# A change to a kernel

A Trainium2 kernel in raw Bass. Each change is traced through the code before it is run; then its result is given, and at the end why.

## The inputs

From the reference program:

~~~python
kernel_name = 'mk_gps_d1_gnn_r8_e2f42a'
~~~

The reference program's inputs, by name, type and shape:

~~~text
x: float32 [6250, 256]
src: int32 [200000]
dst: int32 [200000]
L0_gnn_W0: float32 [256, 256]
L0_gnn_b0: float32 [256]
L0_gnn_g0: float32 [256]
L0_gnn_beta0: float32 [256]
L0_gnn_W1: float32 [256, 256]
L0_gnn_b1: float32 [256]
L0_gnn_g1: float32 [256]
L0_gnn_beta1: float32 [256]
L0_mix_w_qkv: float32 [1536, 256]
L0_mix_w_out: float32 [256, 512]
L0_mix_b_out: float32 [256]
L0_ffn_Wr: float32 [256, 8]
L0_ffn_br: float32 [8]
L0_ffn_W1: float32 [8, 256, 512]
L0_ffn_b1: float32 [8, 512]
L0_ffn_W2: float32 [8, 512, 256]
L0_ffn_b2: float32 [8, 256]
L0_ffn_gamma: float32 [256]
L0_ffn_beta: float32 [256]
~~~

## The kernel

This version passes the check below. Parts that the changes do not touch are left out, as marked.

~~~python
from contextlib import ExitStack
import concourse.bass as bass
from concourse import mybir
F32 = mybir.dt.float32
F16 = mybir.dt.float16
BF16 = mybir.dt.bfloat16
I32 = mybir.dt.int32
U16 = mybir.dt.uint16
ALU = mybir.AluOpType
ACT = mybir.ActivationFunctionType
AX = mybir.AxisListType
P = 128
N = 6250
E = 200000
D = 256
DC = D // P
NT = 50
# ... lines 18 to 20 left out
NP = NT // 2
# ... lines 22 to 25 left out
NE, F = 8, 512
FJ = 2 * F // P
EPS = 1e-5
X_SCALE = 2048.0
CAP = float(-(-N * 5 // (4 * NE)))
LG_W = 11
W = 1 << LG_W
# ... lines 33 to 45 left out
HALF = NT // 2
# ... lines 47 to 70 left out
def loaded(nc, ap, engine, most):
    return nc.values_load_multi_w_load_instructions(
        ap, engines=(engine,), min_val=1, max_val=most,
# ... lines 74 to 80 stand in the diff
PIECE_AT = {PB[q] // 4 - (31 if q < len(PB) - 2 else 88): q for q in range(1, len(PB) - 1)}
# ... lines 82 to 100 left out
        self.eng, self.sem, self.n, self.at = eng, sem, 0, 0
    def link(self, ins):
        ins.then_inc(self.sem, 1)
        self.n += 1
        self.eng.wait_ge(self.sem, self.at + self.n)
        if not isinstance(self.at, int):
            self.eng.nop(nofuse=True)
# ... lines 108 to 130 left out
def gps_layer(nc, x, src, dst, w0, b0, g0, be0, w1, b1, g1, be1, wq, wkv, wo, bo,
              wr, br, fw1, fb1, fw2, fb2, ga, be, out):
    ctx = ExitStack()
    with ctx:
        def sb(name, shape, dt=F32):
            return ctx.enter_context(nc.sbuf_tensor(name, shape, dt))
        def sem(name):
            return ctx.enter_context(nc.semaphore(name))
# ... lines 139 to 146 left out
        xn = sb("xn", [P, NT * D])
        tabs = sb("tabs", [P, NT * XW // 2])
        ringf = sb("ring", [P, NT * P])
        big = sb("big", [P, 4096])
        xT = [sb(f"xT{b}", [P, 2 * D]) for b in range(2)]
# ... lines 152 to 158 left out
        uinv = sb("uinv", [P, NT])
        small = sb("small", [P, 320])
        msc = sb("mix_small", [P, 320])
        ident = sb("ident", [P, P])
        ones = sb("ones", [P, P])
        ones_b = sb("ones_b", [P, P], BF16)
        valid = sb("valid", [P, 1])
        eps_c = sb("eps_c", [P, 1])
        scale_c = sb("scale_c", [P, 2])
        unscale_c = sb("unscale_c", [P, 2])
# ... lines 169 to 172 left out
        fsc = sb("product_scales", [P, 16])
        zsc = sb("z_scales", [P, 2])
# ... lines 175 to 222 left out
        wq_s = tabs[:, 4096:5120]
# ... lines 224 to 230 stand in the diff
        fw_part = [outer[:, 6656 + n * 2048:6656 + (n + 1) * 2048] for n in range(3)]
        fw_max = small[:, 286:294]
        g_s = big[:, 0:512]
        gw = [big[:, 512:1024], big[:, 1024:1536]]
# ... lines 235 to 240 left out
        hp = ringf[:, 0:2048].bitcast(F16).rearrange("p (s h c) -> p s h c", s=4, h=2)
# ... lines 242 to 249 stand in the diff
        slab = [ringf[:, n * 1600:(n + 1) * 1600].bitcast(F16).rearrange("p (c r) -> p c r", r=P) for n in range(4)]
        slab_a = [outer[:, n * 1600:(n + 1) * 1600].bitcast(F16).rearrange("p (c r) -> p c r", r=P) for n in range(4)]
# ... lines 252 to 255 left out
        ps = ctx.enter_context(nc.psum_tensor("banks", [P, 4096], F32))
        bank = [ps[:, n * 512:(n + 1) * 512] for n in range(8)]
# ... lines 258 to 276 left out
        def two(ap):
            return ap.rearrange("p (t d) -> p t d", t=2)
        def both(ap):
            return ap.unsqueeze(1).to_broadcast([P, 2, D])
        def tile(buf, t, n=1):
            return buf[:, bass.ds(t * D, n * D)]
        s_edges, s_w, s_wmix = sem("edges_in"), sem("weights_in"), sem("mix_weights_in")
# ... lines 284 to 300 left out
        s_sc = sem("table_scales")
        s_sq1, s_rs1, s_nmr, s_nrm = sem("ln1_var"), sem("ln1_std"), sem("ln1_scale"), sem("ln1_done")
        s_hi = sem("table1_high")
        s_lo = [sem("table0_low"), sem("table1_low")]
        s_tab = [sem("table0_written"), sem("table1_written")]
        s_hrow = [sem("heavy_rows0"), sem("heavy_rows1")]
        s_wc = sem("kv_weights_centred")
        s_mtp, s_mxT, s_kvp, s_kvc, s_kvq, s_kvr, s_kvs, s_kn, s_dots = (
            sem("mix_transposed"), sem("mix_xT"), sem("kv_product"), sem("kv_copied"), sem("kv_squares"),
            sem("kv_var"), sem("kv_std"), sem("k_scaled"), sem("dots_added"))
        s_dd, s_mp, s_mc, s_gp, s_gc = (sem("dots_diag"), sem("m_product"), sem("m_copied"),
# ... lines 312 to 314 left out
        s_slab = [[sem(f"slab{l}_slot{n}_in") for n in range(4)] for l in range(2)]
# ... lines 316 to 326 stand in the diff
        s_gb = [sem(f"h{l}_affine") for l in range(2)]
# ... lines 328 to 333 left out
        s_wmax, s_wred, s_rowmax, s_scrow, s_scall = ([sem(f"weights{n}_in") for n in range(3)], sem("weights_reduced"), sem("maxima_in_rows"),
# ... lines 335 to 356 left out
        def _(sp):
            sp.dma_start(e_src, src).then_inc(s_edges, 16)
            sp.dma_start(e_dst, dst).then_inc(s_edges, 16)
            for n in range(5):
                w = NT // 5 * P
# ... lines 362 to 371 stand in the diff
            sp.dma_start(borow, bo).then_inc(s_w, 16)
            sp.dma_start(wr_s[:, :].rearrange("p (c e) -> p c e", c=DC), wr.rearrange("(c p) e -> p c e", p=P)).then_inc(s_w, 16)
            sp.dma_start(br_s[:, :], br).then_inc(s_w, 16)
            sp.wait_ge(s_zt, 1)
            sp.dma_start(rests.rearrange("(b p) c -> p b c", p=P), zero_t.unsqueeze(1).to_broadcast([P, RB, P])).then_inc(s_zeroed, 16)
# ... lines 377 to 510 left out
        def _(pool):
# ... lines 512 to 549 left out
            def affine(l, p):
                pool.wait_ge(s_nr[l], p + 1)
                pool.nop(nofuse=True)
                pool.tensor_tensor(two(tile(xn, p * 2, 2)), two(tile(xn, p * 2, 2)), both(gvec[l][1]),
                                   op=ALU.add).then_inc(s_gb[l], 1)
            def heavy_rows(l):
# ... lines 556 to 563 stand in the diff
                pool.wait_ge(s_xf, p + 1)
                pool.nop(nofuse=True)
                if isinstance(p, int) and p == 0:
                    pool.tensor_copy(mean_acc, tile(xn, 0, 2)).then_inc(s_macc, 1)
# ... lines 568 to 590 left out
        def _(act):
            act.wait_ge(s_const, CONSTS)
            def norm(t):
                act.activation(tile(xn, t), tile(xs, t), ACT.Identity, bias=nmr[:, t:t + 1], scale=rstd[:, t:t + 1]).then_inc(s_nrm, 1)
            def mix_xT(t):
                act.wait_ge(s_mtp, t + 1)
                if t >= 2:
# ... lines 598 to 603 stand in the diff
# ... lines 604 to 624 left out
            def window(w):
# ... lines 626 to 629 left out
# ... lines 630 to 635 stand in the diff
# ... lines 636 to 639 left out
            act.activation(rstd[:, :], var_all, ACT.Sqrt, bias=eps_c[:, :]).then_inc(s_rs1, 1)
# ... lines 641 to 685 left out
# ... lines 686 to 703 stand in the diff
                act.activation(std_of(n, b), var_of(n, b), ACT.Sqrt, bias=eps_c[:, :]).then_inc(s_std[n], 1)
            def silu(l, p):
                act.wait_ge(s_gb[l], p + 1)
                act.nop(nofuse=True)
                act.activation(tile(xn, p * 2, 2), tile(xn, p * 2, 2), ACT.Silu).then_inc(s_y[l], 1)
            def xfT(p):
                act.wait_ge(s_ft, p + 1)
                act.activation(xfp[:, p * 2:p * 2 + 2, 0:D], two(bank[XF_BANKS[p % 3]]), ACT.Copy, scale=X_SCALE).then_inc(s_fc, 1)
# ... lines 712 to 719 stand in the diff
# ... lines 720 to 723 left out
# ... lines 724 to 734 stand in the diff
# ... lines 735 to 737 left out
                    for n in range(*XF_LOWS[3]):
# ... lines 739 to 746 stand in the diff
# ... lines 747 to 794 left out
        def _(pe):
            mm = pe.matmul
            PARTS = ((0, 0), (0, 1), (1, 0))
            pe.wait_ge(s_const, CONSTS)
            def turn(keys):
                for h in range(2):
                    for c in range(h * 8, h * 8 + 8):
                        m = pe.transpose(ps[:, c * P:(c + 1) * P], keys[:, c * P:(c + 1) * P], ident[:, :])
                    yield m
# ... lines 804 to 810 stand in the diff
            def kv_product(t):
                pe.wait_ge(s_mxT, t + 1)
                if t >= 1:
                    pe.wait_ge(s_kvc, t)
                for h in range(2):
                    for c in range(DC):
# ... lines 817 to 822 stand in the diff
# ... lines 823 to 832 left out
            def window(w):
                if WINDOWS[w] == 0:
# ... lines 835 to 845 stand in the diff
                window(w)
            for n in range(ROUNDS):
                pe.wait_ge(s_rows, n + 1)
                for m in turn(sort[home[n]]):
                    m.then_inc(s_turned, 1)
                window(ROW_WINDOWS + n)
            pe.wait_ge(s_first, 1)
            pe.wait_ge(s_mxT, NT)
            mm(bank[6][:, 0:1], shift, chunk_end[:, CH:CH + 1], start=True, stop=True).then_inc(s_firstp, 1)
            dots_to(NT)
            mm(bank[7], zeros[:, 0:P], zeros, start=False, stop=True).then_inc(s_dots, 1)
# ... lines 857 to 883 left out
            def transposes(stage_b, out_bank):
                for q in range(2 * DC):
                    m = pe.transpose(out_bank[:, q * P:(q + 1) * P], stage_b[:, q * P:(q + 1) * P], ident[:, :])
                return m
# ... lines 888 to 904 left out
            def run_turn(n):
# ... lines 906 to 913 left out
                elif n == 2:
                    m = pe.transpose(bank[7][0:1, 0:P], h_a[:, W - 1:W], ident[:, :])
# ... lines 916 to 943 stand in the diff
                for c in range(DC):
                    mm(bank[6][:, q * D:(q + 1) * D], xT[p % 2][:, (q * DC + c) * P:(q * DC + c + 1) * P],
                       g_s[:, c * D:(c + 1) * D], start=c == 0, stop=False)
                mm(bank[6][:, q * D:(q + 1) * D], ones[0:1, :], borow, start=False, stop=True).then_inc(s_op, 1)
# ... lines 948 to 965 left out
            for n in range(NG):
# ... lines 967 to 990 left out
                if n == M_AT + 12:
# ... lines 992 to 999 stand in the diff
# ... lines 1000 to 1005 left out
            def columns(l, p, b, q, cbs):
                o = bank[(b if l == 0 else 1 - b) * 2 + q]
                for cb in cbs:
                    a = slab[(q if l == 0 else 1 - q) * 2 + cb // HALF][:, cb % HALF, :]
                    if l == 0:
                        mm(o[:, 0:D + 1], a, xtab[l][:, cb, D:2 * D + 1], start=cb == 0, stop=False)
                        m = mm(o[:, 0:D], a, xtab[l][:, cb, 0:D], start=False, stop=cb == NT - 1)
                    else:
                        m = mm(o, a, xtab[l][:, cb, 0:2 * D], start=cb == 0, stop=cb == NT - 1)
                return m
            def slab_in(l, p, q, h):
                pe.wait_ge(s_slab[l][(q if l == 0 else 1 - q) * 2 + h], (p + 1) * 16 * (h + 1))
            def agg_free(l, p, q):
                if not isinstance(p, int) or p >= (2 if l else 4):
                    pe.wait_ge(s_z[l], (p - 2) * 2 + q + 1)
            def dense(l, p, b, q, h):
                if h == 0:
# ... lines 1023 to 1056 stand in the diff
                    for b in range(2):
# ... lines 1058 to 1060 left out
            for t in range(4):
# ... lines 1062 to 1091 stand in the diff
            for h in range(2):
                slab_in(1, 0, 1, h)
                columns(1, 0, 0, 1, range(h * HALF, (HALF, 46)[h]))
            pe.wait_ge(s_lo[1], NP)
            for q in range(2):
                columns(1, 0, 0, q, range(46, HEAVY))
# ... lines 1098 to 1105 stand in the diff
                pe.wait_ge(s_xf, p + 1)
                if p >= 3:
                    pe.wait_ge(s_fl, p - 2)
                transposes(xn[:, p * 2 * D:(p + 1) * 2 * D], bank[XF_BANKS[p % 3]]).then_inc(s_ft, 1)
# ... lines 1110 to 1130 stand in the diff
            pe.wait_ge(s_mrow, 1)
# ... lines 1132 to 1183 left out
        def _(dve):
# ... lines 1185 to 1271 left out
            def x_scales():
                dve.wait_ge(s_rs1, 1)
# ... lines 1274 to 1280 stand in the diff
                dve.tensor_tensor(wg, wg, small[:, 0:32].unsqueeze(2).to_broadcast([P, 32, DH]), op=ALU.add).then_inc(s_wc, 1)
                dve.memset(zeros, 0.0).then_inc(s_wc, 1)
# ... lines 1283 to 1490 left out
            def weights_max(n):
# ... lines 1492 to 1494 left out
                else:
                    part, to = fw_part[n % 3][:, 0:NE * F // P], small[:, 46:47]
                dve.tensor_reduce(to, part, axis=AX.X, op=ALU.max, apply_absolute_value=True).then_inc(s_wred, 1)
            def scale_rows(mx, to, back):
                link(dve.tensor_scalar(mx, mx, 2.0 ** -30, 2.0 ** 60, op0=ALU.max, op1=ALU.min))
                mxi = mx.bitcast(I32)
                link(dve.tensor_scalar(mxi, mxi, 0x7F800000, None, op0=ALU.bitwise_and))
                link(dve.tensor_scalar(to.bitcast(I32), mxi, -1.0, float(268 << 23), op0=ALU.mult, op1=ALU.add))
# ... lines 1503 to 1535 stand in the diff
                link(dve.tensor_scalar(small[:, 40:41], small[:, 40:41], 2.0 ** -60, 2.0 ** 60, op0=ALU.max, op1=ALU.min))
# ... lines 1537 to 1577 stand in the diff
                dve.scalar_tensor_tensor(xtab[0][:, p * 2:p * 2 + 2, D:2 * D], rows, scale_c[:, 0:1],
                                         xtab[0][:, p * 2:p * 2 + 2, 0:D], op0=ALU.mult, op1=ALU.subtract).then_inc(s_lo[0], 1)
            def beside_steps(n):
# ... lines 1581 to 1589 left out
                if n == M_AT + 17:
# ... lines 1591 to 1598 stand in the diff
# ... lines 1599 to 1617 left out
            def table_low(l, p):
                dve.wait_ge(s_hi, p + 1)
# ... lines 1620 to 1625 stand in the diff
            dve.wait_ge(s_cell, G)
            def z_tile(l, p, b, q):
                t = p * 2 + q
                was_ahead = l == 0 and isinstance(p, int) and p < 2
                if was_ahead:
# ... lines 1631 to 1640 stand in the diff
                if l == 0:
# ... lines 1642 to 1657 stand in the diff
# ... lines 1658 to 1661 left out
            def scaled(l, p, b):
# ... lines 1663 to 1665 left out
                for q in range(2):
                    t = p * 2 + q
                    ins = dve.scalar_tensor_tensor(tile(xn, t), tile(xn, t), std_of(l, b)[:, q:q + 1], gvec[l][0],
# ... lines 1669 to 1675 stand in the diff
# ... lines 1676 to 1696 left out
            def xfT_low(p):
                dve.wait_ge(s_fc, p + 1)
                dve.scalar_tensor_tensor(xfp[:, p * 2:p * 2 + 2, D:2 * D], two(bank[XF_BANKS[p % 3]]), X_SCALE,
# ... lines 1700 to 1715 stand in the diff
                scaled(1, q, 0)
                dve.wait_ge(s_nr[1], q + 1)
                dve.tensor_tensor(two(tile(xn, q * 2, 2)), two(tile(xn, q * 2, 2)), both(gvec[1][1]), op=ALU.add).then_inc(s_gb[1], 1)
# ... lines 1719 to 1726 left out
            for l in range(2):
                if l == 1:
                    link(dve.tensor_scalar(small[:, 0:NT], uinv[:, :], unscale_c[:, 1:2], None, op0=ALU.mult))
# ... lines 1730 to 1739 stand in the diff
# ... lines 1740 to 1742 left out
# ... lines 1743 to 1758 stand in the diff
                with dve.Fori(looped, (NP - 1) // 2) as i:
# ... lines 1760 to 1764 left out
                if l == 1:
# ... lines 1766 to 1772 stand in the diff
# ... lines 1773 to 1891 left out
    rows = np.zeros((NT * P, D), a["x"].dtype)
# ... lines 1893 to 1912 left out
~~~

## The check

Each version is built for the chip and then run in the instruction-level simulator with its race detector on. The run must end, and the outputs must be finite and agree with the reference within bounds. A version can fail by a data race, a semaphore race, a deadlock, NaN or inf, wrong values, a read of memory that it has not written, or a refusal by the build. The simulator fills memory that was never written with NaN and refuses most reads of bytes that still belong to an earlier tile.

## Change 1, to the kernel above

~~~diff
--- before.py
+++ after.py
@@ -74,7 +74,7 @@
         skip_runtime_bounds_check_because="one plus a cell's number, or a count of steps: both from the staircase")[1]
 def windows_before(w):
     return sum(n > 0 for n in WINDOWS[:w])
-M_AT, HEAVY_AT, SCALES_AT = 2, 26, 132
+M_AT, HEAVY_AT, SCALES_AT = 2, 26, 126
 OUT_AT = {**{140 + 8 * i: i for i in range(10)}, **{260 + 8 * i: 10 + i for i in range(11)},
           **{388 + 8 * i: 21 + i for i in range(4)}}
 TABLE_AT = {142 + 11 * i: i for i in range(NP)}
@@ -224,7 +224,6 @@
         wo_s = tabs[:, 5120:6144]
         kv = [tabs[:, 6144 + n * 1024:6144 + (n + 1) * 1024] for n in range(4)]
         kv_sq = [tabs[:, 0:1024], tabs[:, 1024:2048], ringf[:, 4096:5120], ringf[:, 5120:6144]]
-        kv_of = kv[0]
         m_s = tabs[:, 10240:11264]
         dots_s = tabs[:, 11264:11776]
         zeros = tabs[:, 11776:12288]
@@ -242,8 +241,10 @@
         gab, beb = fvec[:, 0:D], fvec[:, D:2 * D]
         brow = [big[:, 2560:2816], big[:, 2816:3072]]
         b2two = xT[0][:, :]
-        gwp = [w.bitcast(F16).rearrange("p (h c) -> p h c", h=2) for w in gw]
-        bparts = [brow[l].bitcast(BF16) for l in range(2)]
+        gwp = gw[1].bitcast(F16).rearrange("p (h c) -> p h c", h=2)
+        bparts = brow[1].bitcast(BF16)
+        gwt = big[:, 3328:3840].bitcast(F16).rearrange("p (h c) -> p h c", h=2)
+        bpart = [big[:, n * P:(n + 1) * P].bitcast(BF16) for n in range(3)]
         borow, b2row = big[0:1, 3072:3328], b2two[:, 0:D]
         stage = [big[:, 3328:3840], big[:, 0:512]]
         xTs = [t[:, :].bitcast(F16).rearrange("p (h c) -> p h c", h=2) for t in xT]
@@ -316,11 +317,9 @@
         s_half = [sem(f"slab{l}_used") for l in range(2)]
         s_back = sem("residual_back")
         s_z = [sem(f"z{l}") for l in range(2)]
-        s_zt_ = [sem(f"z{l}_transposed") for l in range(2)]
-        s_zl = [sem(f"zT{l}_low") for l in range(2)]
-        s_zc = [sem(f"zT{l}_copied") for l in range(2)]
-        s_h = [sem(f"h{l}_product") for l in range(2)]
-        s_hc = [sem(f"h{l}_copied") for l in range(2)]
+        s_yp, s_yc, s_bias = sem("first_product"), sem("first_product_copied"), sem("first_bias_added")
+        s_zt_, s_zl, s_zc = sem("z_transposed"), sem("zT_low"), sem("zT_copied")
+        s_h, s_hc = sem("h_product"), sem("h_copied")
         s_var = [sem("h0_var"), sem("h1_var"), sem("residual_var")]
         s_std = [sem("h0_std"), sem("h1_std"), sem("residual_std")]
         s_nr = [sem(f"h{l}_normalised") for l in range(2)]
@@ -362,10 +361,12 @@
                 sp.dma_start(xs[:, n * 2560:(n + 1) * 2560].rearrange("p (t d) -> p t d", d=D),
                              x[n * w:(n + 1) * w, :].rearrange("(t p) d -> p t d", p=P)).then_inc(s_x, 16)
             sp.dma_start(wkv_s.rearrange("p (c e) -> p c e", c=DC), wkv.rearrange("(c p) e -> p c e", p=P)).then_inc(s_wmix, 16)
+            sp.dma_start(gw[0].rearrange("p (c e) -> p c e", c=DC), w0.rearrange("(c p) e -> p c e", p=P)).then_inc(s_wmix, 16)
             sp.dma_start(wq_s.rearrange("p (c e) -> p c e", c=PAIRS), wq.rearrange("(c p) e -> p c e", p=P)).then_inc(s_wmix, 16)
             sp.dma_start(wo_s.rearrange("p (c e) -> p c e", c=PAIRS), wo.rearrange("(c p) e -> p c e", p=P)).then_inc(s_wmix, 16)
             for l, (w, g, b, r) in enumerate(((w0, g0, be0, b0), (w1, g1, be1, b1))):
-                sp.dma_start(gw[l].rearrange("p (c e) -> p c e", c=DC), w.rearrange("(c p) e -> p c e", p=P)).then_inc(s_w, 16)
+                if l == 1:
+                    sp.dma_start(gw[l].rearrange("p (c e) -> p c e", c=DC), w.rearrange("(c p) e -> p c e", p=P)).then_inc(s_w, 16)
                 sp.dma_start(gvec[l][0], g.to_broadcast([P, D])).then_inc(s_w, 16)
                 sp.dma_start(gvec[l][1], b.to_broadcast([P, D])).then_inc(s_w, 16)
                 sp.dma_start(brow[l], r.to_broadcast([P, D])).then_inc(s_w, 16)
@@ -556,8 +557,16 @@
                 pool.wait_ge(s_tab[l], NP * 16)
                 pool.indirect_dma_start(xtab[l][:, HEAVY, 0:2 * D], None, table[l],
                                         bass.IndirectOffsetOnAxis(ap=h_node, axis=0)).then_inc(s_hrow[l], 16)
+            def bias(p):
+                pool.tensor_tensor(two(tile(xn, p * 2, 2)), two(tile(xn, p * 2, 2)), both(brow[0]), op=ALU.add).then_inc(s_bias, 1)
             heavy_rows(0)
-            with pool.Fori(0, NP) as p:
+            pool.wait_ge(s_lo[0], NP)
+            for p in range(4):
+                bias(p)
+            with pool.Fori(0, NP - 4) as p:
+                affine(0, p)
+                bias(p + 4)
+            for p in range(NP - 4, NP):
                 affine(0, p)
             heavy_rows(1)
             def sum_rows(p):
@@ -598,6 +607,9 @@
                     act.wait_ge(s_kvp, t - 1)
                     act.wait_ge(s_xts[t % 2], t // 2 * 16)
                 act.activation(xT[t % 2][:, 0:D], bank[6][:, 0:D], ACT.Copy).then_inc(s_mxT, 1)
+            def first_rows(t):
+                act.wait_ge(s_yp, t + 1)
+                act.activation(tile(xn, t), bank[6][:, D:2 * D], ACT.Copy).then_inc(s_yc, 1)
             def kv_copies(t):
                 act.wait_ge(s_kvp, t + 1)
                 if t >= 4:
@@ -630,6 +642,7 @@
                 for t in range(WSTART[w], WSTART[w + 1]):
                     if t == 0:
                         mix_xT(0)
+                    first_rows(t)
                     kv_copies(t)
                     if t + 1 < NT:
                         mix_xT(t + 1)
@@ -686,18 +699,16 @@
             def table_high(l, p):
                 act.activation(xtab[l][:, bass.ds(p * 2, 2), 0:D], two(tile(xn, p * 2, 2)), ACT.Copy,
                                scale=scale_c[:, l:l + 1]).then_inc(s_hi, 1)
-            def zT(l, p, b):
-                act.wait_ge(s_zt_[l], p + 1)
+            def zT(p, b):
+                act.wait_ge(s_zt_, p + 1)
                 if not isinstance(p, int) or p >= 2:
-                    act.wait_ge(s_h[l], p - 1)
-                elif l == 1:
-                    act.wait_ge(s_h[0], NP)
+                    act.wait_ge(s_h, p - 1)
                 act.nop(nofuse=True)
-                act.activation(xTs[b][:, 0, :], bank[4 + b], ACT.Copy, scale=zsc[:, l:l + 1]).then_inc(s_zc[l], 1)
-            def h_rows(l, p, b):
-                act.wait_ge(s_h[l], p + 1)
+                act.activation(xTs[b][:, 0, :], bank[4 + b], ACT.Copy, scale=zsc[:, 1:2]).then_inc(s_zc, 1)
+            def h_rows(p, b):
+                act.wait_ge(s_h, p + 1)
                 act.nop(nofuse=True)
-                act.activation(tile(xn, p * 2, 2), bank[6 + b], ACT.Copy, scale=fsc[:, 12 + l:13 + l]).then_inc(s_hc[l], 1)
+                act.activation(tile(xn, p * 2, 2), bank[6 + b], ACT.Copy, scale=fsc[:, 13:14]).then_inc(s_hc, 1)
             def deviations(n, p, b):
                 act.wait_ge(s_var[n], p + 1)
                 act.nop(nofuse=True)
@@ -712,8 +723,6 @@
             for n in range(2):
                 act.wait_ge(s_spill[n], sum(p % 2 == n for p in range(NP)) * 16)
             def first_layer(p, b):
-                zT(0, p, b)
-                h_rows(0, p, b)
                 deviations(0, p, b)
                 silu(0, p)
                 act.wait_ge(s_y[0], p + 1)
@@ -724,11 +733,11 @@
             act.dma_start(res.rearrange("p (t d) -> p t d", d=D), spill.rearrange("(t p) d -> p t d", p=P)).then_inc(s_back, 16)
             def second_layer(p, b):
                 if isinstance(p, int) and p == NP - 1:
-                    zT(1, p, b)
+                    zT(p, b)
                     deviations(2, p - 1, 1 - b)
                     for n in range(*XF_LOWS[0]):
                         xfT(n)
-                    h_rows(1, p, b)
+                    h_rows(p, b)
                     deviations(1, p, b)
                     for n in range(*XF_LOWS[1]):
                         xfT(n)
@@ -739,8 +748,8 @@
                         xfT(n)
                     deviations(2, p, b)
                     return
-                zT(1, p, b)
-                h_rows(1, p, b)
+                zT(p, b)
+                h_rows(p, b)
                 deviations(1, p, b)
                 silu(1, p)
                 if not isinstance(p, int) or p < NP - 2:
@@ -804,7 +813,7 @@
             def mix_transposes(t):
                 pe.wait_ge(s_nrm, t + 1)
                 if t >= 1:
-                    pe.wait_ge(s_mxT, t)
+                    pe.wait_ge(s_yc, t)
                 for c in range(DC):
                     m = pe.transpose(bank[6][:, c * P:(c + 1) * P], xn[:, t * D + c * P:t * D + (c + 1) * P], ident[:, :])
                 m.then_inc(s_mtp, 1)
@@ -817,6 +826,12 @@
                         m = mm(bank[4 + h], xT[t % 2][:, c * P:(c + 1) * P],
                                wkv_s[:, c * 1024 + h * 512:c * 1024 + (h + 1) * 512], start=c == 0, stop=c == DC - 1)
                 m.then_inc(s_kvp, 1)
+            def first_product(t):
+                pe.wait_ge(s_mxT, t + 1)
+                for c in range(DC):
+                    m = mm(bank[6][:, D:2 * D], xT[t % 2][:, c * P:(c + 1) * P], gw[0][:, c * D:(c + 1) * D],
+                           start=c == 0, stop=c == DC - 1)
+                m.then_inc(s_yp, 1)
             def dots(t):
                 pe.wait_ge(s_kn, t + 1)
                 b = kv[t % 4]
@@ -835,11 +850,12 @@
                     return
                 for t in range(WSTART[w], WSTART[w + 1]):
                     dots_to(t - 4)
+                    first_product(t)
                     kv_product(t)
                     if t + 1 < NT:
                         mix_transposes(t + 1)
                 dots_to(WSTART[w])
-            pe.wait_ge(s_wc, 2)
+            pe.wait_ge(s_wc, 3)
             mm(bank[7], zeros[:, 0:P], zeros, start=True, stop=False)
             mix_transposes(0)
             for w in range(ROW_WINDOWS):
@@ -916,28 +932,28 @@
                 else:
                     m = pe.transpose(bank[7][:, 0:1], r_end[:, 0:P], ident[0:1, 0:1])
                 m.then_inc(s_runt, 1)
-            def weight_scales():
-                pe.wait_ge(s_wred, 1)
-                for n in range(2):
-                    m = mm(bank[7][0:1, n * P:(n + 1) * P], small[:, 47 + n:48 + n], ident[:, :], start=True, stop=True)
-                m.then_inc(s_rowmax, 1)
+            def first_scale(n):
+                if n == 0:
+                    pe.wait_ge(s_wred, 1)
+                    mm(bank[7][0:1, 0:P], small[:, 48:49], ident[:, :], start=True, stop=True).then_inc(s_rowmax, 1)
+                    return
                 pe.wait_ge(s_scrow, 1)
-                mm(bank[5][:, 0:2], ones[0:1, :], fsc[0:1, 3:5], start=True, stop=True)
-                mm(bank[5][:, 2:4], ones[0:1, :], fsc[0:1, 8:10], start=True, stop=True).then_inc(s_scall, 1)
-            def expert_maxima():
+                mm(bank[7][:, 256:257], ones[0:1, :], fsc[0:1, 4:5], start=True, stop=True)
+                mm(bank[7][:, 257:258], ones[0:1, :], fsc[0:1, 9:10], start=True, stop=True).then_inc(s_scall, 1)
+            def weight_maxima():
                 pe.wait_ge(s_wred, 11)
-                for n in range(3):
+                for n in range(4):
                     m = mm(bank[7][0:1, n * P:(n + 1) * P], small[:, 44 + n:45 + n], ident[:, :], start=True, stop=True)
                 m.then_inc(s_rowmax, 1)
-            def expert_scales():
+            def weight_scales():
                 pe.wait_ge(s_scrow, 2)
-                mm(bank[7][:, 384:387], ones[0:1, :], fsc[0:1, 0:3], start=True, stop=True)
-                mm(bank[7][:, 387:390], ones[0:1, :], fsc[0:1, 5:8], start=True, stop=True).then_inc(s_scall, 1)
+                mm(bank[7][:, 384:388], ones[0:1, :], fsc[0:1, 0:4], start=True, stop=True)
+                mm(bank[7][:, 388:392], ones[0:1, :], fsc[0:1, 5:9], start=True, stop=True).then_inc(s_scall, 1)
             def out_product(p, q):
                 if q == 0:
                     if p == 0:
-                        pe.wait_ge(s_sc, 3)
-                        pe.wait_ge(s_w, 16 * 11)
+                        pe.wait_ge(s_gc, 1)
+                        pe.wait_ge(s_w, 16 * 10)
                     else:
                         pe.wait_ge(s_oa, p)
                     pe.wait_ge(s_xtin[p % 2], 16 * (p // 2 + 1))
@@ -992,8 +1008,8 @@
                     g_products()
                 if n in (HEAVY_AT + 1, HEAVY_AT + 7, HEAVY_AT + 13, HEAVY_AT + 19):
                     run_turn((n - HEAVY_AT) // 6)
-                if n == SCALES_AT - 1:
-                    weight_scales()
+                if n in (SCALES_AT + 1, SCALES_AT + 7):
+                    first_scale((n - SCALES_AT) // 6)
                 for m_ahead, (k, cb) in enumerate(AHEAD):
                     if ahead_group(m_ahead) == n:
                         ahead(k, cb)
@@ -1023,34 +1039,36 @@
                     agg_free(l, p, q)
                 slab_in(l, p, q, h)
                 columns(l, p, b, q, range(h * HALF, (h + 1) * HALF)).then_inc(s_half[l], 1)
-            def z_transposes(l, p, b):
-                pe.wait_ge(s_z[l], p * 2 + 2)
+            def z_transposes(p, b):
+                pe.wait_ge(s_z[1], p * 2 + 2)
                 if not isinstance(p, int) or p >= 2:
-                    pe.wait_ge(s_zl[l], p - 1)
-                transposes(stage[b], bank[4 + b]).then_inc(s_zt_[l], 1)
-            def product(l, p, b):
-                pe.wait_ge(s_zl[l], p + 1)
+                    pe.wait_ge(s_zl, p - 1)
+                transposes(stage[b], bank[4 + b]).then_inc(s_zt_, 1)
+            def product(p, b):
+                pe.wait_ge(s_zl, p + 1)
                 if not isinstance(p, int) or p >= 2:
-                    pe.wait_ge(s_hc[l], p - 1)
-                mm(bank[6 + b], ones_b[0:3, :], bparts[l][0:3, :], start=True, stop=False)
+                    pe.wait_ge(s_hc, p - 1)
+                mm(bank[6 + b], ones_b[0:3, :], bparts[0:3, :], start=True, stop=False)
                 for q in range(2):
                     for c in range(DC):
                         for x, w in PARTS:
                             m = mm(bank[6 + b][:, q * D:(q + 1) * D], xTs[b][:, x, (q * DC + c) * P:(q * DC + c + 1) * P],
-                                   gwp[l][:, w, c * D:(c + 1) * D], start=False, stop=q == 1 and c == DC - 1 and x == 1)
-                m.then_inc(s_h[l], 1)
+                                   gwp[:, w, c * D:(c + 1) * D], start=False, stop=q == 1 and c == DC - 1 and x == 1)
+                m.then_inc(s_h, 1)
             def pair(l, p, b):
                 dense(l, p, b, 0, 0)
                 dense(l, p, b, 0, 1)
-                z_transposes(l, p - 1, 1 - b)
+                if l == 1:
+                    z_transposes(p - 1, 1 - b)
                 first = l == 0 and isinstance(p, int) and p == 5
                 if first:
-                    pe.wait_ge(s_hc[0], 4)
-                    expert_maxima()
+                    pe.wait_ge(s_z[0], 4)
+                    weight_maxima()
                 dense(l, p, b, 1, 0)
                 if first:
-                    expert_scales()
-                product(l, p - 1, 1 - b)
+                    weight_scales()
+                if l == 1:
+                    product(p - 1, 1 - b)
                 dense(l, p, b, 1, 1)
             def middle(l, first):
                 with pe.Fori(first, (NP - 1) // 2) as i:
@@ -1062,30 +1080,19 @@
                 mm(bank[4 + t][:, 0:D + 1], rest_a[t], xtab[0][:, HEAVY, D:2 * D + 1], start=False, stop=False, skip_group_check=True)
                 mm(bank[4 + t][:, 0:D], rest_a[t], xtab[0][:, HEAVY, 0:D], start=False, stop=True, skip_group_check=True).then_inc(s_ahead, 1)
             dense(0, 2, 0, 0, 1)
-            z_transposes(0, 0, 0)
             dense(0, 2, 0, 1, 0)
-            pe.wait_ge(s_z[0], 4)
-            product(0, 0, 0)
-            z_transposes(0, 1, 1)
             dense(0, 2, 0, 1, 1)
-            product(0, 1, 1)
             for p in range(3, 6):
                 pair(0, p, p % 2)
             middle(0, 3)
             dense(0, NP - 1, 0, 0, 0)
             dense(0, NP - 1, 0, 0, 1)
-            z_transposes(0, NP - 2, 1)
             pe.wait_ge(s_z[0], 2 * NP - 2)
             pe.wait_ge(s_lo[1], NP - 5)
             slab_in(1, 0, 0, 0)
-            columns(1, 0, 0, 0, range(0, 12))
-            product(0, NP - 2, 1)
-            columns(1, 0, 0, 0, range(12, 16))
-            z_transposes(0, NP - 1, 0)
-            columns(1, 0, 0, 0, range(16, HALF))
+            columns(1, 0, 0, 0, range(0, HALF))
             slab_in(1, 0, 0, 1)
             columns(1, 0, 0, 0, range(HALF, 30))
-            product(0, NP - 1, 0)
             for cb in range(30, 46, 2):
                 pe.wait_ge(s_lo[1], cb // 2 + 1)
                 columns(1, 0, 0, 0, range(cb, cb + 2))
@@ -1098,8 +1105,7 @@
             pe.wait_ge(s_hrow[1], 16)
             for q in range(2):
                 columns(1, 0, 0, q, range(HEAVY, NT)).then_inc(s_half[1], 2)
-            pe.wait_ge(s_zl[0], NP)
-            pe.wait_ge(s_hc[0], NP)
+            pe.wait_ge(s_z[0], 2 * NP)
             pair(1, 1, 1)
             middle(1, 1)
             def xf_transposes(p):
@@ -1110,21 +1116,21 @@
             agg_free(1, NP - 1, 0)
             slab_in(1, NP - 1, 0, 0)
             columns(1, NP - 1, 0, 0, range(0, 12))
-            z_transposes(1, NP - 2, 1)
+            z_transposes(NP - 2, 1)
             columns(1, NP - 1, 0, 0, range(12, HALF)).then_inc(s_half[1], 1)
-            product(1, NP - 2, 1)
+            product(NP - 2, 1)
             dense(1, NP - 1, 0, 0, 1)
             pe.wait_ge(s_z[1], 2 * NP - 2)
             xf_transposes(0)
-            z_transposes(1, NP - 1, 0)
+            z_transposes(NP - 1, 0)
             xf_transposes(1)
             xf_transposes(2)
-            product(1, NP - 1, 0)
+            product(NP - 1, 0)
             for p in range(3, XF_EARLY):
                 xf_transposes(p)
             pe.wait_ge(s_macc, NP - 1)
             pe.wait_ge(s_xf, NP)
-            pe.wait_ge(s_zl[1], NP)
+            pe.wait_ge(s_zl, NP)
             for q in range(2):
                 mm(bank[4][0:1, 0:D], ones[:, 0:1], mean_acc[:, q * D:(q + 1) * D], start=q == 0, stop=False)
             mm(bank[4][0:1, 0:D], valid[:, :], tile(xn, LAST), start=False, stop=True).then_inc(s_mean, 1)
@@ -1274,7 +1280,11 @@
                 link(dve.reciprocal(rstd[:, :], rstd[:, :]))
                 dve.scalar_tensor_tensor(nmr[:, :], mean_all, -1.0, rstd[:, :], op0=ALU.mult, op1=ALU.mult).then_inc(s_nmr, 1)
             def centre_kv():
-                dve.wait_ge(s_wmix, 48)
+                dve.wait_ge(s_wmix, 64)
+                gwv = gw[0].rearrange("p (c e) -> p c e", c=DC)
+                link(dve.tensor_reduce(small[:, 32:32 + DC], gwv, axis=AX.X, op=ALU.add))
+                link(dve.tensor_scalar(small[:, 32:32 + DC], small[:, 32:32 + DC], -1.0 / D, None, op0=ALU.mult))
+                dve.tensor_tensor(gwv, gwv, small[:, 32:32 + DC].unsqueeze(2).to_broadcast([P, DC, D]), op=ALU.add).then_inc(s_wc, 1)
                 wg = wkv_s.rearrange("p (g e) -> p g e", e=DH)
                 link(dve.tensor_reduce(small[:, 0:32], wg, axis=AX.X, op=ALU.add))
                 link(dve.tensor_scalar(small[:, 0:32], small[:, 0:32], -1.0 / DH, None, op0=ALU.mult))
@@ -1503,33 +1513,39 @@
                 dve.tensor_scalar(back.bitcast(I32), mxi, -float(14 << 23), None, op0=ALU.add).then_inc(s_scrow, 1)
             def row_maxima(mx, count):
                 link(dve.tensor_reduce(mx, bank[7][0:1, 0:count * P].rearrange("o (n p) -> o n p", p=P), axis=AX.X, op=ALU.max))
-            def expert_maxima():
+            def weight_maxima():
                 dve.wait_ge(s_wred, 10)
                 dve.tensor_reduce(small[:, 44:46], fw_max.rearrange("p (n h) -> p n h", h=4), axis=AX.X, op=ALU.max).then_inc(s_wred, 1)
                 dve.wait_ge(s_rowmax, 2)
-                mx = small[0:1, 308:311]
-                row_maxima(mx, 3)
+                mx = small[0:1, 308:312]
+                row_maxima(mx, 4)
                 link(dve.scalar_tensor_tensor(mx[:, 2:3], mx[:, 0:1], 256.0, mx[:, 2:3], op0=ALU.mult, op1=ALU.add))
-                scale_rows(mx, fsc[0:1, 0:3], fsc[0:1, 5:8])
-            def expert_scales():
+                scale_rows(mx, fsc[0:1, 0:4], fsc[0:1, 5:9])
+            def weight_scales():
                 dve.wait_ge(s_scall, 2)
-                dve.tensor_copy(fsc[:, 0:3], bank[7][:, 384:387])
-                link(dve.tensor_copy(fsc[:, 5:8], bank[7][:, 387:390]))
+                dve.tensor_copy(fsc[:, 0:4], bank[7][:, 384:388])
+                link(dve.tensor_copy(fsc[:, 5:9], bank[7][:, 388:392]))
                 dve.tensor_scalar(fsc[:, 10:11], fsc[:, 5:6], 1.0 / X_SCALE, None, op0=ALU.mult)
                 link(dve.tensor_tensor(fsc[:, 11:12], fsc[:, 6:7], fsc[:, 7:8], op=ALU.mult))
-            def weight_scales():
-                dve.wait_ge(s_w, 16 * 11)
-                dve.memset(scale_c[:, 0:1], X_SCALE)
-                link(dve.memset(unscale_c[:, 0:1], 1.0 / X_SCALE))
-                dve.sem_inc(s_sc, 1)
-                for l in range(2):
-                    gwv = gw[l].rearrange("p (c e) -> p c e", c=DC)
-                    link(dve.tensor_reduce(small[:, 0:DC], gwv, axis=AX.X, op=ALU.add))
-                    link(dve.tensor_reduce(small[:, DC:DC + 1], brow[l], axis=AX.X, op=ALU.add))
-                    link(dve.tensor_scalar(small[:, 0:DC + 1], small[:, 0:DC + 1], -1.0 / D, None, op0=ALU.mult))
-                    link(dve.tensor_tensor(gwv, gwv, small[:, 0:DC].unsqueeze(2).to_broadcast([P, DC, D]), op=ALU.add))
-                    link(dve.tensor_scalar(brow[l], brow[l], small[:, DC:DC + 1], None, op0=ALU.add))
-                    link(dve.tensor_reduce(small[:, 47 + l:48 + l], gw[l], axis=AX.X, op=ALU.max, apply_absolute_value=True))
+            def first_scale(n):
+                if n == 0:
+                    dve.wait_ge(s_w, 16 * 10)
+                    dve.memset(uinv[:, NT - 1:NT], 0.0)
+                    dve.tensor_reduce(small[:, 48:49], gw[0], axis=AX.X, op=ALU.max, apply_absolute_value=True).then_inc(s_wred, 1)
+                    link(dve.tensor_reduce(small[:, 0:1], brow[0], axis=AX.X, op=ALU.add))
+                    link(dve.tensor_scalar(small[:, 0:1], small[:, 0:1], -1.0 / D, None, op0=ALU.mult))
+                    link(dve.tensor_scalar(brow[0], brow[0], small[:, 0:1], None, op0=ALU.add))
+                elif n == 1:
+                    dve.wait_ge(s_rowmax, 1)
+                    mx = small[0:1, 311:312]
+                    row_maxima(mx, 1)
+                    link(dve.tensor_scalar(mx, mx, 256.0, None, op0=ALU.mult))
+                    scale_rows(mx, fsc[0:1, 4:5], fsc[0:1, 9:10])
+                else:
+                    dve.wait_ge(s_scall, 1)
+                    dve.tensor_copy(scale_c[:, 0:1], bank[7][:, 256:257])
+                    link(dve.tensor_copy(unscale_c[:, 0:1], bank[7][:, 257:258]))
+            def second_scale():
                 link(dve.tensor_reduce(small[:, 40:41], gvec[0][0], axis=AX.X, op=ALU.max, apply_absolute_value=True))
                 link(dve.tensor_reduce(small[:, 41:42], gvec[0][1], axis=AX.X, op=ALU.max, apply_absolute_value=True))
                 link(dve.scalar_tensor_tensor(small[:, 40:41], small[:, 40:41], 16.0, small[:, 41:42], op0=ALU.mult, op1=ALU.add))
@@ -1537,41 +1553,38 @@
                 bits = small[:, 42:43].bitcast(I32)
                 link(dve.tensor_scalar(bits, small[:, 40:41].bitcast(I32), 0x7F800000, None, op0=ALU.bitwise_and))
                 link(dve.tensor_scalar(scale_c[:, 1:2].bitcast(I32), bits, -1.0, float(268 << 23), op0=ALU.mult, op1=ALU.add))
-                link(dve.tensor_scalar(unscale_c[:, 1:2].bitcast(I32), bits, -float(14 << 23), None, op0=ALU.add))
-                dve.sem_inc(s_sc, 1)
-                dve.sem_inc(s_wred, 1)
-                dve.wait_ge(s_rowmax, 1)
-                mx = small[0:1, 311:313]
-                row_maxima(mx, 2)
-                scale_rows(mx, fsc[0:1, 3:5], fsc[0:1, 8:10])
-                dve.wait_ge(s_scall, 1)
-                dve.tensor_copy(fsc[:, 3:5], bank[5][:, 0:2])
-                link(dve.tensor_copy(fsc[:, 8:10], bank[5][:, 2:4]))
-                link(dve.tensor_scalar(zsc[:, :], scale_c[:, :], 0.5, None, op0=ALU.mult))
-                link(dve.scalar_tensor_tensor(fsc[:, 12:14], unscale_c[:, :], 2.0, fsc[:, 8:10], op0=ALU.mult, op1=ALU.mult))
-                link(dve.tensor_tensor(fsc[:, 14:16], zsc[:, :], fsc[:, 3:5], op=ALU.mult))
-                part = [kv_of[:, n * P:(n + 1) * P].bitcast(BF16) for n in range(3)]
-                gwt = kv_of[:, 512:1024].bitcast(F16).rearrange("p (h c) -> p h c", h=2)
-                for l in range(2):
-                    link(dve.tensor_scalar(gwt[:, 0, :], gw[l], fsc[:, 3 + l:4 + l], None, op0=ALU.mult))
-                    link(dve.scalar_tensor_tensor(gwt[:, 1, :], gw[l], fsc[:, 3 + l:4 + l], gwt[:, 0, :], op0=ALU.mult, op1=ALU.subtract))
-                    link(dve.tensor_copy(gwp[l], gwt))
-                    link(dve.tensor_scalar(brow[l], brow[l], fsc[:, 14 + l:15 + l], None, op0=ALU.mult))
-                    for n in range(3):
-                        link(dve.tensor_copy(part[n], brow[l]))
-                        if n < 2:
-                            link(dve.tensor_tensor(brow[l], brow[l], part[n], op=ALU.subtract))
-                    for n in reversed(range(3)):
-                        link(dve.tensor_copy(bparts[l][0:n + 1, :].rearrange("p (t d) -> p t d", t=2),
-                                             part[n][0:n + 1, :].unsqueeze(1).to_broadcast([n + 1, 2, D])))
-                dve.memset(uinv[:, NT - 1:NT], 0.0)
-                dve.sem_inc(s_sc, 1)
+                dve.tensor_scalar(unscale_c[:, 1:2].bitcast(I32), bits, -float(14 << 23), None, op0=ALU.add).then_inc(s_sc, 1)
+                dve.wait_ge(s_sc, 1)
+            def centre_second():
+                gwv = gw[1].rearrange("p (c e) -> p c e", c=DC)
+                link(dve.tensor_reduce(small[:, 0:DC], gwv, axis=AX.X, op=ALU.add))
+                link(dve.tensor_reduce(small[:, DC:DC + 1], brow[1], axis=AX.X, op=ALU.add))
+                link(dve.tensor_scalar(small[:, 0:DC + 1], small[:, 0:DC + 1], -1.0 / D, None, op0=ALU.mult))
+                link(dve.tensor_tensor(gwv, gwv, small[:, 0:DC].unsqueeze(2).to_broadcast([P, DC, D]), op=ALU.add))
+                link(dve.tensor_scalar(brow[1], brow[1], small[:, DC:DC + 1], None, op0=ALU.add))
+                link(dve.tensor_reduce(small[:, 47:48], gw[1], axis=AX.X, op=ALU.max, apply_absolute_value=True))
+            def second_weights():
+                link(dve.tensor_scalar(zsc[:, 1:2], scale_c[:, 1:2], 0.5, None, op0=ALU.mult))
+                link(dve.scalar_tensor_tensor(fsc[:, 13:14], unscale_c[:, 1:2], 2.0, fsc[:, 8:9], op0=ALU.mult, op1=ALU.mult))
+                link(dve.tensor_tensor(fsc[:, 15:16], zsc[:, 1:2], fsc[:, 3:4], op=ALU.mult))
+                link(dve.tensor_scalar(gwt[:, 0, :], gw[1], fsc[:, 3:4], None, op0=ALU.mult))
+                link(dve.scalar_tensor_tensor(gwt[:, 1, :], gw[1], fsc[:, 3:4], gwt[:, 0, :], op0=ALU.mult, op1=ALU.subtract))
+                link(dve.tensor_copy(gwp, gwt))
+                link(dve.tensor_scalar(brow[1], brow[1], fsc[:, 15:16], None, op0=ALU.mult))
+                for n in range(3):
+                    link(dve.tensor_copy(bpart[n], brow[1]))
+                    if n < 2:
+                        link(dve.tensor_tensor(brow[1], brow[1], bpart[n], op=ALU.subtract))
+                for n in reversed(range(3)):
+                    link(dve.tensor_copy(bparts[0:n + 1, :].rearrange("p (t d) -> p t d", t=2),
+                                         bpart[n][0:n + 1, :].unsqueeze(1).to_broadcast([n + 1, 2, D])))
             def mixed(p):
                 dve.wait_ge(s_op, 2 * p + 2)
                 dve.wait_ge(s_xin[p % 2], 16 * (p // 2 + 1))
                 dve.tensor_tensor(xin[p % 2], xin[p % 2], bank[6], op=ALU.add).then_inc(s_oa, 1)
             def table0(p):
                 if p == 0:
+                    dve.wait_ge(s_yc, NT)
                     dve.memset(xtab[0][:, :, 2 * D:XW], 1.0)
                 rows = two(tile(xn, p * 2, 2))
                 link(dve.tensor_scalar(xtab[0][:, p * 2:p * 2 + 2, 0:D], rows, scale_c[:, 0:1], None, op0=ALU.mult))
@@ -1591,8 +1604,8 @@
                     g_copy()
                 if n >= HEAVY_AT and (n - HEAVY_AT) % 6 == 0 and n <= HEAVY_AT + 24:
                     runs((n - HEAVY_AT) // 6)
-                if n == SCALES_AT:
-                    weight_scales()
+                if n in (SCALES_AT, SCALES_AT + 6, SCALES_AT + 12):
+                    first_scale((n - SCALES_AT) // 6)
                 if n - 7 in OUT_AT:
                     mixed(OUT_AT[n - 7])
                 if n in TABLE_AT:
@@ -1620,6 +1633,8 @@
                 dve.nop(nofuse=True)
                 dve.scalar_tensor_tensor(xtab[l][:, bass.ds(p * 2, 2), D:2 * D], two(tile(xn, p * 2, 2)), scale_c[:, l:l + 1],
                                          xtab[l][:, bass.ds(p * 2, 2), 0:D], op0=ALU.mult, op1=ALU.subtract).then_inc(s_lo[l], 1)
+            second_scale()
+            centre_second()
             for n in range(2):
                 dve.wait_ge(s_spill[n], sum(p % 2 == n for p in range(NP)) * 16)
             dve.wait_ge(s_step, STEPS)
@@ -1631,10 +1646,10 @@
                     dve.wait_ge(s_ahead, t + 1)
                 else:
                     dve.wait_ge(s_half[l], t * 2 + 2)
-                if not isinstance(p, int) or p >= 2:
-                    dve.wait_ge(s_zt_[l], p - 1)
-                elif l == 1:
-                    dve.wait_ge(s_zt_[0], NP)
+                if l == 0:
+                    dve.wait_ge(s_bias, p + 1)
+                elif not isinstance(p, int) or p >= 2:
+                    dve.wait_ge(s_zt_, p - 1)
                 dve.nop(nofuse=True)
                 agg = bank[4 + t] if was_ahead else bank[(b if l == 0 else 1 - b) * 2 + q]
                 u = small[:, bass.ds(t, 1)]
@@ -1642,16 +1657,17 @@
                     link(dve.tensor_scalar(uinv[:, bass.ds(t, 1)], agg[:, D:D + 1], 0.25, None, op0=ALU.max))
                     link(dve.reciprocal(uinv[:, bass.ds(t, 1)], uinv[:, bass.ds(t, 1)]))
                     link(dve.tensor_scalar(u, uinv[:, bass.ds(t, 1)], unscale_c[:, 0:1], None, op0=ALU.mult))
-                z, rows = stage[b][:, q * D:(q + 1) * D], tile(xn, t)
+                rows = tile(xn, t)
+                z = stage[b][:, q * D:(q + 1) * D] if l == 1 else rows
                 if l == 1:
                     link(dve.scalar_tensor_tensor(z, agg[:, D:2 * D], u, rows, op0=ALU.mult, op1=ALU.add))
                     rows = z
                 dve.scalar_tensor_tensor(z, agg[:, 0:D], u, rows, op0=ALU.mult, op1=ALU.add).then_inc(s_z[l], 1)
-            def z_low(l, p, b):
-                dve.wait_ge(s_zc[l], p + 1)
+            def z_low(p, b):
+                dve.wait_ge(s_zc, p + 1)
                 dve.nop(nofuse=True)
-                dve.scalar_tensor_tensor(xTs[b][:, 1, :], bank[4 + b], zsc[:, l:l + 1], xTs[b][:, 0, :],
-                                         op0=ALU.mult, op1=ALU.subtract).then_inc(s_zl[l], 1)
+                dve.scalar_tensor_tensor(xTs[b][:, 1, :], bank[4 + b], zsc[:, 1:2], xTs[b][:, 0, :],
+                                         op0=ALU.mult, op1=ALU.subtract).then_inc(s_zl, 1)
             def variances_of(n, buf, p, b):
                 for q in range(2):
                     ins = dve.bn_stats(stats_of(n, b, q), tile(buf, p * 2 + q))
@@ -1669,7 +1685,10 @@
                                                    op0=ALU.mult, op1=ALU.mult)
                 ins.then_inc(s_nr[l], 1)
             def normal_h(l, p, b):
-                dve.wait_ge(s_hc[l], p + 1)
+                if l == 0:
+                    dve.wait_ge(s_z[0], p * 2 + 2)
+                else:
+                    dve.wait_ge(s_hc, p + 1)
                 dve.nop(nofuse=True)
                 variances_of(l, xn, p, b)
                 scaled(l, p, b)
@@ -1700,16 +1719,16 @@
                                          xfp[:, p * 2:p * 2 + 2, 0:D], op0=ALU.mult, op1=ALU.subtract).then_inc(s_fl, 1)
             def last_pairs():
                 p, q = NP - 2, NP - 1
-                z_low(1, p, 1)
+                z_low(p, 1)
                 normal_h(1, p, 1)
                 z_tile(1, q, 0, 0)
                 dve.tensor_copy(stage[0][:, D:2 * D], tile(xn, NT - 1)).then_inc(s_z[1], 1)
                 outcome_sums(p, 1)
-                z_low(1, q, 0)
+                z_low(q, 0)
                 outcome_scaled(p, 1)
                 for n in range(*XF_LOWS[0]):
                     xfT_low(n)
-                dve.wait_ge(s_hc[1], q + 1)
+                dve.wait_ge(s_hc, q + 1)
                 variances_of(1, xn, q, 0)
                 for n in range(*XF_LOWS[1]):
                     xfT_low(n)
@@ -1730,10 +1749,12 @@
                     dve.wait_ge(s_back, 16)
                 def layer(p, b):
                     z_tile(l, p, b, 0)
-                    z_low(l, p - 1, 1 - b)
+                    if l == 1:
+                        z_low(p - 1, 1 - b)
                     normal_h(l, p - 1, 1 - b)
                     if isinstance(p, int) and p == NP - 1:
-                        dve.tensor_copy(stage[b][:, D:2 * D], tile(xn, NT - 1)).then_inc(s_z[l], 1)
+                        dve.wait_ge(s_bias, NP)
+                        dve.sem_inc(s_z[0], 1)
                     else:
                         z_tile(l, p, b, 1)
                     outcome(l, p - 1, 1 - b)
@@ -1743,16 +1764,16 @@
                 if l == 0:
                     z_tile(0, 1, 1, 0)
                     z_tile(0, 1, 1, 1)
-                    z_low(0, 0, 0)
                     normal_h(0, 0, 0)
                     outcome(0, 0, 0)
                     for p in range(2, 5):
                         layer(p, p % 2)
                         for n in range((p - 2) * 3, (p - 1) * 3):
                             weights_max(n)
-                    expert_maxima()
+                    weight_maxima()
                     layer(5, 1)
-                    expert_scales()
+                    weight_scales()
+                    second_weights()
                 else:
                     layer(1, 1)
                 first, looped = ch.n, 3 if l == 0 else 1
@@ -1766,7 +1787,6 @@
                     last_pairs()
                     break
                 layer(NP - 1, 0)
-                z_low(l, NP - 1, 0)
                 normal_h(l, NP - 1, 0)
                 outcome(l, NP - 1, 0)
             dve.wait_ge(s_mean, 1)
~~~

### Trace

1. The diff, in order.
- `SCALES_AT` 132 → 126. `kv_of` goes. `gwp` and `bparts` now cover layer 1 only; `gwt` = big 3328:3840 and `bpart` = big 0:384 are scratch.
- Semaphores: `s_yp`, `s_yc`, `s_bias` are new; `s_zt_`, `s_zl`, `s_zc`, `s_h` and `s_hc` become single.
- SP: w0 moves to `s_wmix`. Pool: `bias(p)` on xn.
- ACT: `first_rows(t)` reads bank 6 columns D:2D into xn. Layer 0 loses `zT` and `h_rows`.
- PE: `first_product(t)` writes bank 6; `first_scale`, `weight_maxima` and `weight_scales` use bank 7. Layer 0 loses its transposes and products.
- DVE: centring of w0, `first_scale`, `second_scale`, `centre_second`, `second_weights`; layer 0 `z_tile` works in place in xn.

2. DMA counts. Does `s_w` still reach its waits? Two rounds of four plus bo, wr, br gave 11. Without w0 the printed transfers give 10, and the PE and DVE waits read `16 * 10`. `s_wmix` gets wkv, w0, wq and wo, which is 64, the full count in `centre_kv`. Both agree.

3. `s_wc`: centred w0, centred wkv and the zeros memset give 3, matching `pe.wait_ge(s_wc, 3)`. Each tensor_reduce, scale and add is linked. No stale scalar is read.

4. `first_product`, trip t=0: PE waits `s_mxT` 1, so ACT has finished its copy from bank 6 columns 0:D. PE writes columns D:2D and increments `s_yp` to 1. ACT `first_rows(0)` waits for 1, reads, and increments `s_yc`. `mix_transposes(1)` waits `s_yc` 1. At t=25, `mix_transposes(26)` waits 26. PE writes and ACT reads of bank 6 alternate there. Overwriting xn tile t is safe, since its transposes precede the product in PE order, and matmuls complete in program order.

5. Trip t=49: PE issues `first_product(49)` and `kv_product(49)`, which waits `s_kvc` 49, meaning `kv_copies(48)`. ACT order is `kv_copies(48)`, `mix_xT(49)`, `first_rows(49)`, `kv_copies(49)`. No transpose follows, so no `s_yc` 50 wait follows in the tile loop. After the last window's `dots_to(WSTART[w])`, next on PE stand `pe.wait_ge(s_first, 1)`, `pe.wait_ge(s_mxT, NT)` and `mm(bank[6][:, 0:1], shift, ...)`. `s_mxT` = 50 was reached before `first_product(49)` and says nothing about `first_rows(49)`. Formerly that wait covered the last ACT read of bank 6; now it covers the last but one.

6. Does another printed edge close it? `dots_to(NT)`, which would need kv work from tile 49, comes after the mm. In the last window, `dots_to(t - 4)` and `dots_to(WSTART[w])` precede `kv_copies(49)`. `s_first` is incremented in left-out lines; whether its producer first consumed ACT's later `kv_copies(49)` is not printed. Different columns do not help: the Trainium skill's PSUM page has a TensorE write and a ScalarE read colliding per bank and 32-partition quadrant, also at disjoint columns. The printed lines leave this pair unordered.

7. Weight scales. DVE 126, PE 127, DVE 132, PE 133, DVE 138: `s_wred` 1, `s_rowmax` 1, `s_scrow` 1, `s_scall` 1. `table0` starts at 142, after `scale_c` is copied. In bank 7 the row maxima use 0:128 and the broadcast 256:258, each ordered by those waits. Later, `weight_maxima` waits `s_wred` 11 and `s_z[0]` 4, so ahead tile 3 in bank 7 has been read. Its fourth row, 384:512, is overwritten only after `s_scrow` 2, past the DVE read.

8. Scale value: a normalised row has norm about 16 and a 256-entry weight column norm at most 16·max, so 256·max bounds the product. `scale_rows` puts that bound near 2^14 to 2^15, inside fp16. Centring w0 and the bias subtracts only the row mean, which the norm removes. Values hold.

9. `bias`: the pool waits `s_lo[0]` 25, so every table read of xn has ended and `brow[0]` is final. Four trips, then 21 loop trips cover p=4..24, giving `s_bias` 25. `z_tile(p)` needs p+1, and `affine(p)` precedes `bias(p+4)`. At p=8, bias 8 follows affine 4, which needs DVE's normal of pair 4; that is done in layer 5. No cycle appears.

10. `s_z[0]` end: z tiles 0..48 give 49, and `dve.sem_inc(s_z[0], 1)` gives 50. Before it, `normal_h` of pair 23 waited for 48. No printed wait asks for 49. `normal_h` of pair 24 and PE before `pair(1, 1, 1)` ask for 50, which needs both increments. Sound.

11. Removed PE wait `s_sc` 3: `out_product(0,0)` now waits `s_gc` 1 for `g_s` and `s_w` for borow. `second_scale` sets `scale_c[1]` before `s_nr[0]`, which leads through affine and silu to `table_high`, so its readers are ordered.

12. `second_weights` writes big 0:384 after DVE's mixed steps waited for the out products reading `g_s`. `gwt` shares `stage[0]`, written only in layer 1 later on the same DVE. `bparts` and `gwp` are ready before `s_zl` lets PE read them.

13. Weighing: counts, scales and the in-place layer close. One access stays open, the write to `bank[6][:, 0:1]` against `first_rows(49)`, guarded by the older `s_mxT` and by `s_first`, whose producer is left out. The forecast is a data race on bank 6, with real doubt because an unseen edge through `s_first` could order it.

Verdict before the run: it fails with a data race (chance of passing: 42 in 100).

### Result

The version failed with a data race.

~~~text
PsumBankConflict: PSUM bank conflict (core 0): PE WRITE(banks) and the earlier Activation READ(banks) both use PSUM bank 6, partitions 0-31, and nothing orders them: the earlier instruction is Activation instruction #1072 and engine PE is only synchronized with Activation instructions through #1055.
Prior Instruction I-8331 : ACT Activation wait:S[first_product]>=50 out=[dt.float32@xn_set+12544:[[12800, 128], [1, 256]]] in=[dt.float32@banks_set+3328:[[4096, 128], [1, 256]], 0, 1, 0] func=ActivationFunctionType.Copy  update:S[first_product_copied]++1
Current Instruction I-12235 :  PE Matmult wait:S[mix_xT]>=50 out=[dt.float32@banks_set+3072:[[4096, 128], [1, 1]]] in=[dt.float32@outer_set+12048:[[12850, 128], [1, 1]], dt.float32@ring_set+6272:[[6400, 128], [1, 128]]] start_tensor_calc=True stop_tensor_calc=True tile_size=(128, 128) tile_position=(0, 0)  update:S[first_steps_shifted]++1
~~~

## Trying a fix

Step 5 found this fault. The prior instruction, with `first_product` >= 50 and offset 3328, is `first_rows(49)`; the current one, with `mix_xT` >= 50 and offset 3072, is the `shift` matmul. It must wait for `s_yc` at NT instead.

~~~diff
--- before.py
+++ after.py
@@ -867,5 +867,5 @@
                 window(ROW_WINDOWS + n)
             pe.wait_ge(s_first, 1)
-            pe.wait_ge(s_mxT, NT)
+            pe.wait_ge(s_yc, NT)
             mm(bank[6][:, 0:1], shift, chunk_end[:, CH:CH + 1], start=True, stop=True).then_inc(s_firstp, 1)
             dots_to(NT)
~~~

`first_rows(49)` makes the fiftieth increment of `s_yc`, so its read of bank 6 ends before the matmul. It needs only `first_product(49)`, already issued on PE, so no cycle appears. `mix_xT(49)` precedes it on ACT, so the old edge is kept. The main risk is a second fault in left-out users of bank 7, `big` or `small`, hidden until now. Chance of passing: 77 in 100.

The patched version passed the check.

The run confirms that the new wait closes the fault, and no second fault showed; the patched version was not run on a chip. The patch cures: PE now waits for the ACT read of bank 6 that comes last before this matmul. The try's "It needs only `first_product(49)`" is false: on in-order ACT, `first_rows(49)` also stands behind `kv_copies(48)` and `mix_xT(49)`.

## Why change 1 failed

A write to a PSUM bank has to be ordered after the last earlier read by another engine in the same bank and 32-partition quadrant. Before the change `mix_xT(49)` was ACT's last read of bank 6 ahead of the `shift` matmul, so `s_mxT` at NT protected that matmul. The change put `first_rows(49)` after it, and `s_mxT` does not count that read. By the Trainium skill's PSUM page, a collision on a chip raises an error and mostly gives wrong read data; the fault would show there if the two accesses overlap in time (not run).

The trace in hindsight. The forecast was right. Step 5 decided it, by finding that `s_mxT` 50 "says nothing about `first_rows(49)`". Step 6 left open the left-out producer of `s_first`; the message settles that doubt, since it shows no edge on PE as late as that read. Step 3's "Each tensor_reduce, scale and add is linked" is wrong for the adds: both carry `.then_inc(s_wc, 1)` and no `link`. Step 6's statement that `dots_to(WSTART[w])` precedes `kv_copies(49)` is unsupported: the call stands after `kv_product(49)` on PE, and no printed line orders it before that copy. Neither touches the finding.

To carry over. When a change adds a later reader to a PSUM bank, check every next write to that bank by another engine, including the one after the loop, and ask whether its wait, or some other chain of waits, still puts it after the last reader. Disjoint columns do not excuse it where the two touch the same 32-partition quadrant.
